# A change to a kernel

A Trainium2 kernel in raw Bass. Each change is traced through the code before it is run; then its result is given, and at the end why.

## The inputs

From the reference program:

~~~python
kernel_name = 'mk_gnn_preln_d2_gnn_r64_2385e5'
~~~

The reference program's inputs, by name, type and shape:

~~~text
x: float32 [50000, 96]
src: int32 [12500]
dst: int32 [12500]
edge_attr_96: float32 [12500, 96]
L0_gnn_W_self: float32 [96, 96]
L0_gnn_W_neigh: float32 [96, 96]
L0_gnn_b: float32 [96]
L1_gnn_W_edge: float32 [96, 96]
L1_gnn_b_edge: float32 [96]
L1_gnn_eps: float32 []
L1_gnn_W1: float32 [96, 96]
L1_gnn_b1: float32 [96]
L1_gnn_W2: float32 [96, 96]
L1_gnn_b2: float32 [96]
~~~

## The kernel

This version passes the check below. Parts that the changes do not touch are left out, as marked.

~~~python
from collections import Counter
from contextlib import ExitStack, contextmanager
import numpy as np
import concourse.bass as bass
from concourse import mybir
N_NODES = 50000
N_EDGES = 12500
H = 96
LN_EPS = 1e-5
P = 128
RING = 4
ACT_TILES = ((), (), (0, 1), (2, 3), (4, 5), (6, 7))
OWN_TILES = (8, 9)
HALF = 5
UNIT = 2 * HALF
COLS = HALF * P
K1 = H + 1
PAIRS = -(-N_NODES // (UNIT * P))
ROWS = N_NODES // (P * UNIT) * UNIT
SLOTS = -(-N_EDGES // (UNIT * P)) * UNIT * P
ETILES = SLOTS // P
EUNITS = ETILES // UNIT
CHUNKS = 2 * EUNITS
FULL_ROWS = N_EDGES // P
REST = N_EDGES - FULL_ROWS * P
MAP_ROWS = 80
BIG = 1 << 17
f32, bf16, i32 = mybir.dt.float32, mybir.dt.bfloat16, mybir.dt.int32
ALU = mybir.AluOpType
ACT = mybir.ActivationFunctionType
class Tally:
    def __init__(self):
        self.base, self.now, self.per, self.i = Counter(), Counter(), {}, None
    def at(self, name, k=1):
        fixed = self.base[name] + self.now[name] + k
        if self.i is None or not self.per.get(name):
            return fixed
        return self.i * self.per[name] + fixed
    def take(self, name, n=1):
        value = self.at(name)
        self.now[name] += n
        return value
    @contextmanager
    def loop(self, engine, times, per):
        self.base.update(self.now)
        self.now.clear()
        with engine.Fori(0, times) as i:
            self.i, self.per = i, per
            yield i
            for name, n in self.now.items():
                assert n == per.get(name, 0), (name, n, per.get(name))
        self.i, self.per = None, {}
        self.now.clear()
        for name, n in per.items():
            self.base[name] += n * times
LN_TICKS = 12
RSQRT_MAGIC = float(0x5F1FFFF9 - (1 << 22) - (1 << 30))
RSQRT_K, RSQRT_C = 0.703952253, 0.703952253 * 2.38924456
NODES_TWICE = {"F0": 6, "F1": 10, "F2": 4, "N0": 4, "N1": 4, "z1": 2, "z2": 2}
def build(nc, x, src, dst, edge_attr, w_self, w_neigh, b_self, w_edge, b_edge, eps, w1, b1, w2, b2, out):
    slot_of_node = nc.dram_tensor("slot_of_node", (N_NODES, 1), i32, kind="Internal").ap()
    x_slots = nc.dram_tensor("x_slots", (2 * EUNITS, P, UNIT * H), f32, kind="Internal").ap()
    table = [nc.dram_tensor(f"neigh_table{l}", (SLOTS, H), f32, kind="Internal").ap() for l in range(3)]
    edge_rows = nc.dram_tensor("edge_rows", (SLOTS, H), f32, kind="Internal").ap()
    with ExitStack() as ctx:
        def sb(name, shape, dt=f32):
            return ctx.enter_context(nc.sbuf_tensor(name, shape, dt))
        def sem(name):
            return ctx.enter_context(nc.semaphore(name))
        ident = sb("ident", [P, P])
        w_raw = sb("w_raw", [H, 5, H])
        WS = sb("WS", [K1, K1])
        WN = sb("WN", [K1, K1])
        WE = sb("WE", [K1, H])
        W1 = sb("W1", [K1, H])
        W1S = sb("W1S", [K1, H])
        W2 = sb("W2", [K1, H])
        eps1 = sb("eps1", [P, 1])
# ... lines 79 to 82 left out
        end_idx = sb("end_idx", [P, ETILES, 2], i32)
# ... lines 84 to 86 left out
        ering = sb("ering", [P, 2, UNIT, 2], i32)
        qring = sb("qring", [P, 2, UNIT], i32)
        R = sb("R", [P, RING, UNIT, H])
        z1 = sb("z1", [P, UNIT, K1])
        z2 = sb("z2", [P, UNIT, K1])
        ha = sb("ha", [K1, COLS])
        hb = sb("hb", [K1, COLS])
        ga = sb("ga", [K1, COLS])
        gb = sb("gb", [K1, COLS])
        state = sb("state", [K1, 2 * SLOTS])
        same = sb("same", [K1, SLOTS], bf16)
        xg = sb("xg", [P, 2, UNIT, H])
        G = sb("G", [P, 2, HALF, H])
        T = sb("T", [P, 2, HALF, H])
        S = sb("S", [K1, 2, COLS])
        rdeg = sb("rdeg", [P, ETILES])
        er = sb("er", [P, HALF, H])
        st = sb("st", [P, 2 * UNIT, 6])
        mean = sb("mean", [P, 2 * UNIT])
        diff = sb("diff", [P, 2 * UNIT])
        var = sb("var", [P, 2 * UNIT])
        rstd = sb("rstd", [P, 2 * UNIT])
        shift = sb("shift", [P, UNIT])
        F = {f"F{k}": ctx.enter_context(nc.psum_tensor(f"F{k}", [P, 1024], f32)) for k in range(3)}
        Nb = {f"N{k}": ctx.enter_context(nc.psum_tensor(f"N{k}", [P, 512], f32)) for k in range(2)}
        full = {k: sem(f"{k}_full") for k in (*F, *Nb)}
        done = {k: sem(f"{k}_done") for k in (*F, *Nb)}
        z_full = {k: sem(f"{k}_full") for k in ("z1", "z2", "z3")}
        z2_act = sem("z2_act")
        shift_ready = sem("shift_ready")
        ln_tick = sem("ln_tick")
# ... lines 118 to 122 left out
        idx_copied = sem("idx_copied")
        map_in = [sem(f"map_in{u}") for u in range(2)]
        q_in = [sem(f"q_in{u}") for u in range(2)]
        q_copied = sem("q_copied")
        pool_order = sem("pool_order")
        g_zero = [sem(f"g_zero{u}") for u in range(2)]
        g_in = [sem(f"g_in{u}") for u in range(2)]
        scanned = sem("scanned")
        deg_done = sem("deg_done")
# ... lines 132 to 147 left out
        edges_copied = sem("edges_copied")
        e_in = [sem(f"e_in{u}") for u in range(2)]
        state_copied = sem("state_copied")
        x1_tick = sem("x1_tick")
        h_mixed = sem("h_mixed")
        yo = [sem(f"yo{u}") for u in range(2)]
        def node_rows(t, pair):
            own = t[0:P * ROWS, :].rearrange("(p r) f -> p r f", p=P)
            return own[:, bass.ds(pair * UNIT, UNIT), :]
        def last_rows(t):
            return t[N_NODES - P * UNIT:N_NODES, :].rearrange("(p r) f -> p r f", p=P)
        def slot_rows(t, chunk):
            return t[bass.ds(chunk * COLS, COLS), :].rearrange("(t p) f -> p t f", p=P)
        block = ctx.enter_context(nc.Block())
        @block.sync
        def _(sp):
# ... lines 164 to 179 left out
            for m, b in ((WS, b_self), (WE, b_edge), (W1, b1), (W1S, b1), (W2, b2)):
                sp.dma_start(m[H:K1, 0:H], b.rearrange("(a f) -> a f", a=1)).then_inc(loaded_b, 16)
            sp.dma_start(eps1[:], eps.rearrange("(a f) -> a f", a=1).broadcast_to([P, 1])).then_inc(loaded_b, 16)
            dst_all = state[:, SLOTS:SLOTS + N_EDGES].bitcast(i32)
            dst_row = dst.rearrange("(a e) -> a e", a=1)
# ... lines 185 to 192 left out
            def nodes(i, k, load=True, sage=True, last=False):
                if load:
                    sp.wait_ge(y_out[k], 16 * (i + 1))
                    rows = last_rows(x) if last else node_rows(x, 4 * i + 4 + k)
                    sp.dma_start(R[:, k], rows).then_inc(x_in[k], 16)
                t.take("N1", int(sage))
                sp.wait_ge(done["N1"], t.take("N1") + 1)
                b = (k + 1) % RING
                if last and not load:
                    for j in range(RING):
                        sp.wait_ge(y_out[j], 16 * (PAIRS // RING - (j == b)))
                rows = last_rows(out) if last and not load else node_rows(out, 4 * i + 1 + k)
                sp.dma_start(rows, R[:, b]).then_inc(y_out[b], 16)
            t.take("N1")
            nodes(-1, 3, load=False)
            TURNS = PAIRS // RING - 1
# ... lines 209 to 217 left out
            with t2.loop(sp, EUNITS, {"u": 1}) as i:
                for u in range(2):
                    sp.wait_ge(xg_in[u], 16 * UNIT * t2.at("u"))
                    sp.dma_start(x_slots[bass.ds(2 * i + u, 1), :, :].rearrange("a p c -> (a p) c"),
                                 xg[:, u].rearrange("p t f -> p (t f)")).then_inc(xg_out[u], 16)
                t2.take("u")
            for l in range(3):
                with t.loop(sp, EUNITS, {"T": 2}) as i:
                    for u in range(2):
                        sp.wait_ge(t_full, t.take("T"))
                        sp.dma_start(slot_rows(table[l], 2 * i + u), T[:, u]).then_inc(t_out[u], 16)
            sp.wait_ge(t_out[0], 16 * 3 * EUNITS)
            sp.wait_ge(t_out[1], 16 * 3 * EUNITS)
            sp.wait_ge(xg_out[0], 16 * EUNITS)
            sp.wait_ge(xg_out[1], 16 * EUNITS)
            sp.wait_ge(edges_copied, 32)
            def last_loads(i, u):
                for k, j in ((0, i), (1, i + EUNITS)):
                    sp.dma_start(xg[:, 0, k * HALF:(k + 1) * HALF, :].rearrange("p t f -> p (t f)"),
                                 x_slots[bass.ds(j, 1), :, u * HALF * H:(u + 1) * HALF * H]
                                 .rearrange("a p c -> (a p) c")).then_inc(e_in[u], 16)
                sp.dma_start(T[:, 0], slot_rows(table[2], 2 * i + u)).then_inc(e_in[u], 16)
                sp.dma_start(er[:], slot_rows(edge_rows, 2 * i + u)).then_inc(e_in[u], 16)
            with t.loop(sp, EUNITS, {"N1": 4}) as i:
                for u in range(2):
                    sp.wait_ge(done["N1"], t.take("N1", 2))
                    last_loads(i, u)
            sp.wait_ge(yo[0], 16 * HALF * EUNITS)
            sp.wait_ge(yo[1], 16 * HALF * EUNITS)
        @block.gpsimd
        def _(pool):
            t = Tally()
            pool.memset(ident[:], 0.0).then_inc(consts_pool, 1)
            pool.memset(G[:], 0.0).then_inc(consts_pool, 1)
            pool.wait_ge(consts_pool, 2)
# ... lines 253 to 256 left out
            pool.wait_ge(consts_pool, 4)
            def order():
                pool.sem_inc(pool_order, 1)
            def copy_indices(to, of):
                pool.tensor_copy(to, of).then_inc(idx_copied, 1)
                pool.wait_ge(idx_copied, t.take("copy"))
                order()
            def map_unit(unit, u, first):
                if not first:
                    pool.wait_ge(map_in[u], 16 * UNIT * t.at("map", 0))
                    order()
                copy_indices(ering[:, u], end_idx[:, bass.ds(unit * UNIT, UNIT), :])
                for k in range(UNIT):
                    pool.indirect_dma_start(
                        out=slot_of_node, out_offset=bass.IndirectOffsetOnAxis(ap=ering[:, u, k, 0:1], axis=0),
                        in_=ering[:, u, k, 1:2], in_offset=None, bounds_check=N_NODES - 1,
                        oob_is_err=False).then_inc(map_in[u], 16)
            def map_lookup(unit, u):
                copy_indices(iring[:, u], x_idx[:, bass.ds(unit * UNIT, UNIT)])
                for k in range(UNIT):
                    pool.indirect_dma_start(
                        out=qring[:, u, k:k + 1], out_offset=None, in_=slot_of_node,
                        in_offset=bass.IndirectOffsetOnAxis(ap=iring[:, u, k:k + 1], axis=0),
                        bounds_check=N_NODES - 1, oob_is_err=False).then_inc(q_in[u], 16)
            def rows_unit(unit, u, first):
                if not first:
                    pool.wait_ge(xg_out[u], 16 * t.at("rows", 0))
                    order()
                    pool.wait_ge(zg_full, t.at("zg") - 2)
                    order()
                t.take("zg")
                copy_indices(iring[:, u], x_idx[:, bass.ds(unit * UNIT, UNIT)])
                for k in range(UNIT):
                    pool.indirect_dma_start(
                        out=xg[:, u, k, :], out_offset=None, in_=x,
                        in_offset=bass.IndirectOffsetOnAxis(ap=iring[:, u, k:k + 1], axis=0),
                        bounds_check=N_NODES - 1, oob_is_err=False).then_inc(xg_in[u], 16)
            pool.wait_ge(idx_ready, 3)
            pool.wait_ge(map_cleared, 16)
# ... lines 296 to 317 left out
                for u in range(2):
                    rows_unit(2 * i + 2 + u, u, False)
                t.take("rows")
            def neighbours(l, i, u):
                pool.wait_ge(g_zero[u], t.at("g"))
                order()
                copy_indices(iring[:, u, 0:HALF], q_idx[:, bass.ds((2 * i + u) * HALF, HALF)])
                for k in range(HALF):
                    pool.indirect_dma_start(
                        out=G[:, u, k, :], out_offset=None, in_=table[l],
                        in_offset=bass.IndirectOffsetOnAxis(ap=iring[:, u, k:k + 1], axis=0),
                        bounds_check=SLOTS - 1, oob_is_err=False).then_inc(g_in[u], 16)
            pool.wait_ge(q_copied, EUNITS)
            for u in range(2):
# ... lines 332 to 340 left out
            for b in range(RING):
                pool.wait_ge(y_out[b], 16 * (PAIRS // RING))
            for u in range(2):
                pool.wait_ge(t_out[u], 16 * EUNITS * 3)
            t.base["N1"] = 2 * PAIRS
            with t.loop(pool, EUNITS, {"copy": 4, "g": 1, "N1": 4}) as i:
                for u in range(2):
                    neighbours(2, i, u)
                    copy_indices(ering[:, u, 0:HALF], end_idx[:, bass.ds((2 * i + u) * HALF, HALF), :])
                    pool.wait_ge(done["N1"], t.take("N1", 2) + 2)
                    order()
                    for k in range(HALF):
                        pool.indirect_dma_start(
                            out=out, out_offset=bass.IndirectOffsetOnAxis(ap=ering[:, u, k, 0:1], axis=0),
                            in_=R[:, 2 + u, k, :], in_offset=None, bounds_check=N_NODES - 1,
                            oob_is_err=False).then_inc(yo[u], 16)
                t.take("g")
        @block.tensor
        def _(pe):
            t = Tally()
            def claim(name):
                pe.wait_ge(done[name], t.at(name))
            def fill(name, last):
                last.then_inc(full[name], 1)
                t.take(name)
            def transposes(name, z):
                for k in range(HALF):
                    last = nc.tensor.transpose(F[name][0:z.shape[2], k * P:(k + 1) * P], z[:, k, :], ident[:])
                fill(name, last)
            def wide(name, w, h, rows, more=()):
                for lo, n in ((0, 512), (512, COLS - 512)):
                    tiles = [k for k in range(HALF) if lo <= k * P < lo + n] if more else []
                    last = nc.tensor.matmul(F[name][0:rows, lo:lo + n], w, h[:, lo:lo + n] if not callable(h)
                                            else h(lo, n), start=True, stop=True)
                    for k in tiles:
                        last = nc.tensor.matmul(F[name][0:H, k * P:(k + 1) * P], more[k], ident[:],
                                                start=False, stop=True, skip_group_check=True)
                fill(name, last)
            def tall(name, h, w, width):
                for k in range(HALF):
                    last = nc.tensor.matmul(Nb[name][:, k * width:(k + 1) * width], h[:, k * P:(k + 1) * P], w,
                                            start=True, stop=True)
                fill(name, last)
            pe.wait_ge(consts_pool, 3)
            pe.wait_ge(loaded_w, 16 * 5)
            claim("F0")
            for n in range(5):
                last = nc.tensor.transpose(F["F0"][0:H, n * H:(n + 1) * H], w_raw[:, n, :],
                                           ident[0:H, 0:H])
            fill("F0", last)
            pe.wait_ge(rows_ready, 1)
            claim("N0")
            for k in range(3):
                last = nc.tensor.transpose(Nb["N0"][:, k * ETILES:(k + 1) * ETILES], rows_f[:, k, :],
                                           ident[0:ETILES, 0:ETILES])
            fill("N0", last)
            pe.wait_ge(weights_sb, 1)
            pe.wait_ge(loaded_b, 16 * 6)
            pe.wait_ge(consts_dve, 3)
            def nodes(first, second):
                if first:
                    pe.wait_ge(z_full["z1"], t.take("z1"))
                    claim("F0")
                    transposes("F0", z1[:, 0:HALF, :])
# ... lines 405 to 414 left out
                if second:
                    pe.wait_ge(z2_act, t.at("z2"))
                    pe.wait_ge(z_full["z2"], t.at("z2"))
                    t.take("z2")
                    claim("F2")
# ... lines 420 to 442 left out
            with t.loop(pe, EUNITS, {"F2": 4, "zg": 2}):
                for u in range(2):
                    pe.wait_ge(zg_full, t.take("zg"))
                    for half in range(2):
                        claim("F2")
                        transposes("F2", z1[:, half * HALF:(half + 1) * HALF, :])
            for l in range(3):
                def columns(side, c):
                    return lambda lo, n: state[:, bass.ds(side * SLOTS + c * COLS + lo, n)]
                pe.wait_ge(done["F2"], t.at("F2", 0) + 1)
                with t.loop(pe, EUNITS, {"F0": 2 * (l > 0), "N0": 2, "F1": 2 * (l < 2), "scan": 2, "T": 2,
                                         "g": int(l > 0)}) as i:
                    for u in range(2):
                        c = 2 * i + u
                        if l:
                            pe.wait_ge(g_in[u], 16 * HALF * t.at("g"))
                            claim("F0")
                            wide("F0", WS[:], columns(0, c), K1, [G[:, u, k, :] for k in range(HALF)])
                        pe.wait_ge(scanned, t.take("scan"))
                        claim("N0")
                        tall("N0", S[:, u], WN[:], K1)
                        if l < 2:
                            pe.wait_ge(t_full, t.take("T"))
                            claim("F1")
                            wide("F1", WS[:], columns(1, c), K1, [T[:, u, k, :] for k in range(HALF)])
                        else:
                            t.take("T")
                    t.take("g", int(l > 0))
            with t.loop(pe, EUNITS, {"F0": 2, "F1": 4, "F2": 4, "N0": 2, "N1": 4, "z3": 2, "hc": 2, "mix": 2,
                                     "e": 1}) as i:
                for u in range(2):
                    pe.wait_ge(state_copied, t.take("hc"))
                    claim("N0")
                    tall("N0", ha, WS[:, 0:H], H)
                    claim("N1")
                    tall("N1", hb, WS[:, 0:H], H)
                    pe.wait_ge(e_in[u], 16 * 4 * t.at("e"))
                    claim("F2")
                    transposes("F2", er[:, :, :])
                    pe.wait_ge(z_full["z3"], t.take("z3"))
                    claim("F0")
                    transposes("F0", z2[:, 0:HALF, :])
                    claim("F1")
                    transposes("F1", z2[:, HALF:UNIT, :])
                    claim("F2")
                    pe.wait_ge(done["F0"], t.at("F0"))
                    for lo, n in ((0, 512), (512, COLS - 512)):
                        nc.tensor.matmul(F["F2"][0:H, lo:lo + n], WE[:], ga[:, lo:lo + n], start=True, stop=False)
                        last = nc.tensor.matmul(F["F2"][0:H, lo:lo + n], ident[0:H, 0:H], ha[0:H, lo:lo + n],
                                                start=False, stop=True)
                    fill("F2", last)
                    pe.wait_ge(h_mixed, t.take("mix"))
                    claim("F1")
                    wide("F1", W1[:], gb, H)
                    claim("F1")
                    claim("N1")
                    tall("N1", gb, W2[:], H)
                t.take("e")
        @block.scalar
        def _(act):
            t = Tally()
            for name in F:
                act.sem_inc(done[name], 1)
            def drain(name, to, rows, relu=True):
                act.wait_ge(full[name], t.take(name))
                nc.scalar.activation(to, F[name][0:rows, 0:COLS], ACT.Relu if relu else ACT.Copy)\
                    .then_inc(done[name], 1)
            act.wait_ge(full["F0"], t.take("F0"))
            act.wait_ge(consts_dve, 3)
            for n, (m, w) in enumerate(((WS, 0), (WN, 1), (WE, 2), (W1, 3), (W2, 4))):
                last = nc.scalar.activation(m[0:H, 0:H], F["F0"][0:H, w * H:(w + 1) * H], ACT.Copy)
            last = nc.scalar.activation(W1S[0:H, :], F["F0"][0:H, 3 * H:4 * H], ACT.Copy)
            last.then_inc(done["F0"], 1)
            def normalise(rows, tiles):
                for k in tiles:
                    last = nc.scalar.activation(z2[:, k, 0:H], rows[:, k, :], ACT.Identity,
                                                bias=shift[:, k:k + 1], scale=rstd[:, k:k + 1])
                return last
            def nodes(b, first, second):
                for n, tiles in enumerate(ACT_TILES):
                    if first:
                        name, to = (("F0", ha), ("F1", hb))[n % 2]
                        drain(name, to[:], K1)
                    if second and tiles:
                        if not any(ACT_TILES[:n]):
                            act.wait_ge(shift_ready, t.take("shift"))
                        last = normalise(R[:, b], tiles)
                        if not any(ACT_TILES[n + 1:]):
                            last.then_inc(z2_act, 1)
                if second:
                    drain("F2", ga[:], K1)
# ... lines 534 to 542 left out
            with t.loop(act, EUNITS, {"F2": 4}) as i:
                for k in range(4):
                    if k == 0:
                        act.wait_ge(same_ready, 1)
                    drain("F2", state[:, bass.ds((4 * i + k) * COLS, COLS)], K1)
            for l in range(3):
                with t.loop(act, EUNITS, {"F0": 2 * (l > 0), "F1": 2 * (l < 2)}) as i:
                    for u in range(2):
# ... lines 551 to 553 left out
                        if l < 2:
                            drain("F1", state[:, bass.ds(SLOTS + c * COLS, COLS)], K1)
            act.wait_ge(done["F0"], t.at("F0", 0) + 1)
            act.wait_ge(done["F1"], t.at("F1", 0) + 1)
            t.base["N1"] = 2 * PAIRS
            with t.loop(act, EUNITS, {"F0": 2, "F1": 4, "F2": 4, "N1": 4}) as i:
                for u in range(2):
                    c = 2 * i + u
                    act.wait_ge(done["N1"], t.take("N1", 2))
                    nc.scalar.activation(ha[:], state[:, bass.ds(c * COLS, COLS)], ACT.Copy)
                    nc.scalar.activation(hb[:], state[:, bass.ds(SLOTS + c * COLS, COLS)], ACT.Copy)\
                        .then_inc(state_copied, 1)
                    drain("F2", ga[0:H, :], H, relu=False)
                    drain("F0", ha[:], K1)
                    drain("F1", hb[:], K1)
                    drain("F2", ga[0:H, :], H)
                    drain("F1", gb[0:H, :], H)
        @block.vector
        def _(dve):
            t = Tally()
# ... lines 574 to 587 left out
            nc.vector.memset(WS[:], 0.0)
            nc.vector.memset(same[:], 0.0).then_inc(consts_dve, 1)
            dve.wait_ge(consts_dve, 2)
            nc.vector.memset(WN[H:K1, H:K1], 1.0)
            nc.vector.memset(WS[H:K1, H:K1], 1.0).then_inc(consts_dve, 1)
            dve.wait_ge(done["F0"], 2)
            dve.wait_ge(loaded_b, 16 * 6)
            nc.vector.tensor_scalar(eps1[:], eps1[:], 1.0, None, ALU.add).then_inc(dve_prep, 1)
            dve.wait_ge(dve_prep, 1)
            nc.vector.tensor_scalar(W1S[0:H, :], W1S[0:H, :], eps1[0:H, :], None, ALU.mult).then_inc(weights_sb, 1)
            dve.wait_ge(loaded_rows, 16 * 6)
            nc.vector.tensor_copy(rows_f[:, 0, :], rows_i[:, 0, :])
            nc.vector.tensor_scalar(rows_f[:, 1, :], rows_i[:, 1, :], float(N_NODES - 1), None, ALU.min)
            nc.vector.tensor_tensor(cont[:], rows_i[:, 1, :], rows_i[:, 2, :], ALU.is_equal).then_inc(dve_prep, 1)
            dve.wait_ge(dve_prep, 2)
            nc.vector.tensor_scalar(cont[:], cont[:], float(BIG), None, ALU.mult).then_inc(dve_prep, 1)
            dve.wait_ge(dve_prep, 3)
            nc.vector.tensor_tensor(rows_f[:, 2, :], cont[:], rows_i[:, 1, :], ALU.add).then_inc(rows_ready, 1)
            dve.wait_ge(full["N0"], t.take("N0"))
            dve.wait_ge(consts_pool, 4)
            idx_t = Nb["N0"]
# ... lines 609 to 612 left out
            dve.sem_inc(done["N0"], 1)
# ... lines 614 to 617 left out
            def tick(last):
                last.then_inc(ln_tick, 1)
                dve.wait_ge(ln_tick, t.take("ln"))
            def statistics(rows, col):
                for k in range(UNIT):
                    last = nc.vector.bn_stats(st[:, col + k, :], rows[:, k, :])
                return last
            def moments(c):
                nc.vector.tensor_tensor(mean[:, c], st[:, c, 1], st[:, c, 4], ALU.add)
                nc.vector.tensor_tensor(diff[:, c], st[:, c, 1], st[:, c, 4], ALU.subtract)
                tick(nc.vector.scalar_tensor_tensor(out=var[:, c], in0=st[:, c, 2], scalar=H * LN_EPS,
                                                    in1=st[:, c, 5], op0=ALU.add, op1=ALU.add))
                nc.vector.tensor_scalar(mean[:, c], mean[:, c], 0.5, None, ALU.mult)
                tick(nc.vector.scalar_tensor_tensor(out=diff[:, c], in0=diff[:, c], scalar=-0.125, in1=diff[:, c],
                                                    op0=ALU.mult, op1=ALU.mult))
                tick(nc.vector.scalar_tensor_tensor(out=var[:, c], in0=var[:, c], scalar=-0.5 / H,
                                                    in1=diff[:, c], op0=ALU.mult, op1=ALU.add))
                tick(nc.vector.tensor_scalar(rstd[:, c].bitcast(i32), var[:, c].bitcast(i32), -0.5, RSQRT_MAGIC,
                                             ALU.mult, ALU.add))
                tick(nc.vector.scalar_tensor_tensor(out=diff[:, c], in0=var[:, c], scalar=3.0 * RSQRT_K,
                                                    in1=rstd[:, c], op0=ALU.mult, op1=ALU.mult))
                tick(nc.vector.tensor_tensor(diff[:, c], diff[:, c], rstd[:, c], ALU.mult))
                tick(nc.vector.scalar_tensor_tensor(out=rstd[:, c], in0=diff[:, c], scalar=1.5 * RSQRT_C,
                                                    in1=rstd[:, c], op0=ALU.add, op1=ALU.mult))
                tick(nc.vector.scalar_tensor_tensor(out=diff[:, c], in0=var[:, c], scalar=1.0 / 2.25,
                                                    in1=rstd[:, c], op0=ALU.mult, op1=ALU.mult))
                tick(nc.vector.tensor_tensor(diff[:, c], diff[:, c], rstd[:, c], ALU.mult))
                tick(nc.vector.scalar_tensor_tensor(out=diff[:, c], in0=diff[:, c], scalar=5.0 / 3.0,
                                                    in1=diff[:, c], op0=ALU.add, op1=ALU.mult))
                tick(nc.vector.scalar_tensor_tensor(out=rstd[:, c], in0=diff[:, c], scalar=1.25,
                                                    in1=rstd[:, c], op0=ALU.add, op1=ALU.mult))
            def normalise(rows, z, col, tiles=range(UNIT)):
                for k in tiles:
                    last = nc.vector.tensor_scalar(z[:, k, 0:H], rows[:, k, :], mean[:, col + k:col + k + 1],
                                                   rstd[:, col + k:col + k + 1], ALU.subtract, ALU.mult)
                return last
            def layernorm(rows, z):
                tick(statistics(rows, UNIT))
                moments(slice(UNIT, 2 * UNIT))
                return normalise(rows, z, UNIT)
            def add_rows(name, to, rows):
                dve.wait_ge(full[name], t.take(name))
                nc.vector.tensor_tensor(to, rows, Nb[name][:, 0:HALF * H].rearrange("p (t f) -> p t f", f=H),
                                        ALU.add).then_inc(done[name], 1)
# ... lines 662 to 722 left out
            def messages(l, c, u, first):
                if l:
                    dve.wait_ge(done["F0"], t.take("F0") + 1)
                scan(c, u, state[:, bass.ds(c * COLS, COLS)])
                if l:
                    nc.vector.memset(G[:, u], 0.0).then_inc(g_zero[u], 1)
                dve.wait_ge(full["N0"], t.take("N0"))
                sums = Nb["N0"][:, 0:HALF * K1].rearrange("p (t f) -> p t f", f=K1)
                if l == 0:
                    nc.vector.reciprocal(rdeg[:, bass.ds(c * HALF, HALF)], sums[:, :, H]).then_inc(deg_done, 1)
                    dve.wait_ge(deg_done, t.take("deg"))
                if not first:
                    dve.wait_ge(t_out[u], 16 * t.at("t_out", 0))
                    dve.wait_ge(full["F1"], t.at("F1", 0) - 1)
                t.take("F1", int(l < 2))
                nc.vector.tensor_tensor(T[:, u], sums[:, :, 0:H],
                                        rdeg[:, bass.ds(c * HALF, HALF)].unsqueeze(2).broadcast_to([P, HALF, H]),
                                        ALU.mult).then_inc(t_full, 1)
                dve.wait_ge(t_full, t.take("T"))
                dve.sem_inc(done["N0"], 1)
            t.take("F0")
            t.take("F0", 3 * PAIRS)
            for l in range(3):
# ... lines 746 to 753 left out
                with t.loop(dve, EUNITS - start, per) as i:
                    for u in range(2):
                        messages(l, 2 * i + 2 * start + u, u, False)
                    t.take("t_out")
            dve.wait_ge(y_out[2], 16 * (PAIRS // RING))
            dve.wait_ge(y_out[3], 16 * (PAIRS // RING))
            def last(c, u, first):
                dve.wait_ge(e_in[u], 16 * 4 * t.at("e"))
                add_rows("N0", xg[:, 0, lo], xg[:, 0, lo])
                add_rows("N1", xg[:, 0, hi], xg[:, 0, hi])
                dve.wait_ge(done["N1"], t.at("N1", 0) + 1)
                dve.wait_ge(g_in[u], 16 * HALF * (2 * EUNITS + t.at("e")))
                nc.vector.tensor_tensor(xg[:, 0, lo], xg[:, 0, lo], G[:, u], ALU.add)
                nc.vector.tensor_tensor(xg[:, 0, hi], xg[:, 0, hi], T[:, 0], ALU.add).then_inc(x1_tick, 1)
                dve.wait_ge(x1_tick, t.take("x1"))
                nc.vector.memset(G[:, u], 0.0).then_inc(g_zero[u], 1)
                layernorm(xg[:, 0], z2).then_inc(z_full["z3"], 1)
                dve.wait_ge(done["F2"], t.take("F2", 2) + 2)
                scan_rows(c, u)
                dve.wait_ge(done["F1"], t.take("F1", 2) + 1)
                dve.wait_ge(scanned, t.at("scan", 0))
                nc.vector.scalar_tensor_tensor(out=gb[0:H, :], in0=hb[0:H, :], scalar=eps1[0:H, :],
                                               in1=S[0:H, u], op0=ALU.mult, op1=ALU.add).then_inc(h_mixed, 1)
                if not first:
                    dve.wait_ge(yo[u], 16 * HALF * t.at("e", 0))
                add_rows("N1", R[:, 2 + u, lo], xg[:, 0, hi])
            def scan_rows(c, u):
                dve.wait_ge(scanned, t.at("scan", 0))
                nc.vector.tensor_tensor_scan(S[0:H, u], same[0:H, bass.ds(c * COLS, COLS)], ga[0:H, :],
                                             S[0:H, 1 - u, COLS - 1:COLS], ALU.mult, ALU.add)\
                    .then_inc(scanned, 1)
                t.take("scan")
            per = {"e": 1, "N0": 2, "N1": 4, "x1": 2, "ln": 2 * LN_TICKS, "F2": 4, "F1": 4, "scan": 2}
            for u in range(2):
                last(u, u, True)
            t.take("e")
            with t.loop(dve, EUNITS - 1, per) as i:
                for u in range(2):
                    last(2 * i + 2 + u, u, False)
                t.take("e")
_INS = ["x", "src", "dst", "edge_attr_96", "L0_gnn_W_self", "L0_gnn_W_neigh", "L0_gnn_b", "L1_gnn_W_edge",
        "L1_gnn_b_edge", "L1_gnn_eps", "L1_gnn_W1", "L1_gnn_b1", "L1_gnn_W2", "L1_gnn_b2"]
def kernel(**inputs):
    import concourse.bacc as bacc
    from concourse.bass_utils import run_bass_kernel_spmd
    nc = bacc.Bacc("TRN2", target_bir_lowering=False, num_devices=1)
    arrays, args = {}, []
    for name in _INS:
        a = np.ascontiguousarray(inputs[name])
        if a.ndim == 0:
            a = a.reshape(1)
        arrays["in_" + name] = a
        args.append(nc.dram_tensor("in_" + name, a.shape, mybir.dt.from_np(a.dtype), kind="ExternalInput").ap())
    out = nc.dram_tensor("out", (N_NODES, H), f32, kind="ExternalOutput").ap()
    (x, src, dst, edge_attr, w_self, w_neigh, b, w_edge, b_edge, eps, w1, b1, w2, b2) = args
    build(nc, x, src, dst, edge_attr, w_self, w_neigh, b, w_edge, b_edge, eps, w1, b1, w2, b2, out)
    return run_bass_kernel_spmd(nc, [arrays], core_ids=[0]).results[0]["out"]
~~~

## The check

Each version is built for the chip and then run in the instruction-level simulator with its race detector on. The run must end, and the outputs must be finite and agree with the reference within bounds. A version can fail by a data race, a semaphore race, a deadlock, NaN or inf, wrong values, a read of memory that it has not written, or a refusal by the build. The simulator fills memory that was never written with NaN and refuses most reads of bytes that still belong to an earlier tile. The race detector takes semaphore waits and drains, with what follows from them, as order. Queue order serves between TensorE's matmuls and transposes, except in the row-tile case below; on another engine it does not order a compute instruction's write after an earlier compute instruction's read, whatever the distance. It also counts as data races, when nothing orders them, two engines on one PSUM bank and 32-partition quadrant, reads included; two matmuls from different row tiles of one tiling mode into one bank and quadrant; and two Pool instructions in which different Q7 cores both read or both write the same 16 partitions, the cores being counted from each operand's start partition. A wait on an engine's compute instruction covers its earlier compute instructions. Most reads of SBUF or PSUM bytes last written under another tensor's name are refused, padding included.

## Change 1, to the kernel above

~~~diff
--- before.py
+++ after.py
@@ -8,6 +8,7 @@
 H = 96
 LN_EPS = 1e-5
 P = 128
+LAST_ACT = range(5)
 RING = 4
 ACT_TILES = ((), (), (0, 1), (2, 3), (4, 5), (6, 7))
 OWN_TILES = (8, 9)
@@ -56,6 +57,8 @@
 LN_TICKS = 12
 RSQRT_MAGIC = float(0x5F1FFFF9 - (1 << 22) - (1 << 30))
 RSQRT_K, RSQRT_C = 0.703952253, 0.703952253 * 2.38924456
+N1_LAST = 2 * PAIRS
+F2_LAST = 2 * PAIRS + 4 * EUNITS
 NODES_TWICE = {"F0": 6, "F1": 10, "F2": 4, "N0": 4, "N1": 4, "z1": 2, "z2": 2}
 def build(nc, x, src, dst, edge_attr, w_self, w_neigh, b_self, w_edge, b_edge, eps, w1, b1, w2, b2, out):
     slot_of_node = nc.dram_tensor("slot_of_node", (N_NODES, 1), i32, kind="Internal").ap()
@@ -100,7 +103,7 @@
         T = sb("T", [P, 2, HALF, H])
         S = sb("S", [K1, 2, COLS])
         rdeg = sb("rdeg", [P, ETILES])
-        er = sb("er", [P, HALF, H])
+        er = sb("er", [P, 2, HALF, H])
         st = sb("st", [P, 2 * UNIT, 6])
         mean = sb("mean", [P, 2 * UNIT])
         diff = sb("diff", [P, 2 * UNIT])
@@ -111,7 +114,7 @@
         Nb = {f"N{k}": ctx.enter_context(nc.psum_tensor(f"N{k}", [P, 512], f32)) for k in range(2)}
         full = {k: sem(f"{k}_full") for k in (*F, *Nb)}
         done = {k: sem(f"{k}_done") for k in (*F, *Nb)}
-        z_full = {k: sem(f"{k}_full") for k in ("z1", "z2", "z3")}
+        z_full = {k: sem(f"{k}_full") for k in ("z1", "z2")}
         z2_act = sem("z2_act")
         shift_ready = sem("shift_ready")
         ln_tick = sem("ln_tick")
@@ -125,6 +128,7 @@
         q_in = [sem(f"q_in{u}") for u in range(2)]
         q_copied = sem("q_copied")
         pool_order = sem("pool_order")
+        act_order = sem("act_order")
         g_zero = [sem(f"g_zero{u}") for u in range(2)]
         g_in = [sem(f"g_in{u}") for u in range(2)]
         scanned = sem("scanned")
@@ -148,7 +152,6 @@
         edges_copied = sem("edges_copied")
         e_in = [sem(f"e_in{u}") for u in range(2)]
         state_copied = sem("state_copied")
-        x1_tick = sem("x1_tick")
         h_mixed = sem("h_mixed")
         yo = [sem(f"yo{u}") for u in range(2)]
         def node_rows(t, pair):
@@ -231,17 +234,24 @@
             sp.wait_ge(xg_out[0], 16 * EUNITS)
             sp.wait_ge(xg_out[1], 16 * EUNITS)
             sp.wait_ge(edges_copied, 32)
-            def last_loads(i, u):
-                for k, j in ((0, i), (1, i + EUNITS)):
-                    sp.dma_start(xg[:, 0, k * HALF:(k + 1) * HALF, :].rearrange("p t f -> p (t f)"),
+            def last_loads(turn, u, n1=None):
+                if n1 is not None:
+                    sp.wait_ge(done["N1"], n1)
+                for k, j in ((0, turn), (1, turn + EUNITS)):
+                    sp.dma_start(xg[:, u, k * HALF:(k + 1) * HALF, :].rearrange("p t f -> p (t f)"),
                                  x_slots[bass.ds(j, 1), :, u * HALF * H:(u + 1) * HALF * H]
                                  .rearrange("a p c -> (a p) c")).then_inc(e_in[u], 16)
-                sp.dma_start(T[:, 0], slot_rows(table[2], 2 * i + u)).then_inc(e_in[u], 16)
-                sp.dma_start(er[:], slot_rows(edge_rows, 2 * i + u)).then_inc(e_in[u], 16)
-            with t.loop(sp, EUNITS, {"N1": 4}) as i:
-                for u in range(2):
-                    sp.wait_ge(done["N1"], t.take("N1", 2))
-                    last_loads(i, u)
+                sp.dma_start(T[:, u], slot_rows(table[2], 2 * turn + u)).then_inc(e_in[u], 16)
+                if n1 is not None:
+                    sp.wait_ge(full["F2"], F2_LAST + 1 + 2 * (2 * turn + u - 2))
+                sp.dma_start(er[:, u], slot_rows(edge_rows, 2 * turn + u)).then_inc(e_in[u], 16)
+            last_loads(0, 0)
+            last_loads(0, 1)
+            last_loads(1, 0, N1_LAST + 2)
+            last_loads(1, 1, N1_LAST + 1 + 2)
+            with t.loop(sp, EUNITS - 2, {}) as i:
+                for u in range(2):
+                    last_loads(i + 2, u, N1_LAST + 1 + 2 * (2 * i + 2 + u))
             sp.wait_ge(yo[0], 16 * HALF * EUNITS)
             sp.wait_ge(yo[1], 16 * HALF * EUNITS)
         @block.gpsimd
@@ -318,8 +328,8 @@
                 for u in range(2):
                     rows_unit(2 * i + 2 + u, u, False)
                 t.take("rows")
-            def neighbours(l, i, u):
-                pool.wait_ge(g_zero[u], t.at("g"))
+            def neighbours(l, i, u, back=0):
+                pool.wait_ge(g_zero[u], t.at("g", 1 + back))
                 order()
                 copy_indices(iring[:, u, 0:HALF], q_idx[:, bass.ds((2 * i + u) * HALF, HALF)])
                 for k in range(HALF):
@@ -342,19 +352,31 @@
                 pool.wait_ge(y_out[b], 16 * (PAIRS // RING))
             for u in range(2):
                 pool.wait_ge(t_out[u], 16 * EUNITS * 3)
-            t.base["N1"] = 2 * PAIRS
-            with t.loop(pool, EUNITS, {"copy": 4, "g": 1, "N1": 4}) as i:
-                for u in range(2):
-                    neighbours(2, i, u)
-                    copy_indices(ering[:, u, 0:HALF], end_idx[:, bass.ds((2 * i + u) * HALF, HALF), :])
-                    pool.wait_ge(done["N1"], t.take("N1", 2) + 2)
-                    order()
-                    for k in range(HALF):
-                        pool.indirect_dma_start(
-                            out=out, out_offset=bass.IndirectOffsetOnAxis(ap=ering[:, u, k, 0:1], axis=0),
-                            in_=R[:, 2 + u, k, :], in_offset=None, bounds_check=N_NODES - 1,
-                            oob_is_err=False).then_inc(yo[u], 16)
+            def scatter(turn, u, final=False):
+                copy_indices(ering[:, u, 0:HALF], end_idx[:, bass.ds((2 * turn + u) * HALF, HALF), :])
+                pool.wait_ge(done["N1"], N1_LAST + 1 + 2 * (2 * turn + u) + (2 if final else 3))
+                order()
+                for k in range(HALF):
+                    pool.indirect_dma_start(
+                        out=out, out_offset=bass.IndirectOffsetOnAxis(ap=ering[:, u, k, 0:1], axis=0),
+                        in_=R[:, 2 + u, k, :], in_offset=None, bounds_check=N_NODES - 1,
+                        oob_is_err=False).then_inc(yo[u], 16)
+            neighbours(2, 0, 0)
+            neighbours(2, 0, 1)
+            t.take("g")
+            neighbours(2, 1, 0)
+            with t.loop(pool, EUNITS - 2, {"copy": 4, "g": 1}) as i:
                 t.take("g")
+                neighbours(2, i + 1, 1, -1)
+                scatter(i, 0)
+                neighbours(2, i + 2, 0)
+                scatter(i, 1)
+            t.take("g")
+            neighbours(2, EUNITS - 1, 1, -1)
+            scatter(EUNITS - 2, 0)
+            scatter(EUNITS - 2, 1)
+            scatter(EUNITS - 1, 0)
+            scatter(EUNITS - 1, 1, final=True)
         @block.tensor
         def _(pe):
             t = Tally()
@@ -376,10 +398,13 @@
                         last = nc.tensor.matmul(F[name][0:H, k * P:(k + 1) * P], more[k], ident[:],
                                                 start=False, stop=True, skip_group_check=True)
                 fill(name, last)
-            def tall(name, h, w, width):
+            def tall(name, h, w, width, rows=None):
+                if rows is not None:
+                    nc.tensor.matmul(Nb[name][:, 0:HALF * width], ident[:], rows.rearrange("p t f -> p (t f)"),
+                                     start=True, stop=True)
                 for k in range(HALF):
                     last = nc.tensor.matmul(Nb[name][:, k * width:(k + 1) * width], h[:, k * P:(k + 1) * P], w,
-                                            start=True, stop=True)
+                                            start=rows is None, stop=True, skip_group_check=rows is not None)
                 fill(name, last)
             pe.wait_ge(consts_pool, 3)
             pe.wait_ge(loaded_w, 16 * 5)
@@ -446,9 +471,9 @@
                     for half in range(2):
                         claim("F2")
                         transposes("F2", z1[:, half * HALF:(half + 1) * HALF, :])
+            def columns(side, c):
+                return lambda lo, n: state[:, bass.ds(side * SLOTS + c * COLS + lo, n)]
             for l in range(3):
-                def columns(side, c):
-                    return lambda lo, n: state[:, bass.ds(side * SLOTS + c * COLS + lo, n)]
                 pe.wait_ge(done["F2"], t.at("F2", 0) + 1)
                 with t.loop(pe, EUNITS, {"F0": 2 * (l > 0), "N0": 2, "F1": 2 * (l < 2), "scan": 2, "T": 2,
                                          "g": int(l > 0)}) as i:
@@ -468,43 +493,60 @@
                         else:
                             t.take("T")
                     t.take("g", int(l > 0))
-            with t.loop(pe, EUNITS, {"F0": 2, "F1": 4, "F2": 4, "N0": 2, "N1": 4, "z3": 2, "hc": 2, "mix": 2,
-                                     "e": 1}) as i:
-                for u in range(2):
+            def last_step(turn, u, a, b, c):
+                if a:
                     pe.wait_ge(state_copied, t.take("hc"))
+                    pe.wait_ge(g_in[u], 16 * HALF * (2 * EUNITS + turn + 1))
                     claim("N0")
-                    tall("N0", ha, WS[:, 0:H], H)
+                    tall("N0", ha, WS[:, 0:H], H, G[:, u])
+                if c:
+                    claim("F1")
                     claim("N1")
-                    tall("N1", hb, WS[:, 0:H], H)
-                    pe.wait_ge(e_in[u], 16 * 4 * t.at("e"))
-                    claim("F2")
-                    transposes("F2", er[:, :, :])
-                    pe.wait_ge(z_full["z3"], t.take("z3"))
+                    tall("N1", gb, W2[:], H)
+                if a:
+                    pe.wait_ge(e_in[u], 16 * 4 * (turn + 1))
+                    claim("N1")
+                    tall("N1", hb, WS[:, 0:H], H, T[:, u])
+                if b:
+                    pe.wait_ge(z2_act, t.take("z2"))
+                    pe.wait_ge(z_full["z2"], t.at("z2", 0))
                     claim("F0")
                     transposes("F0", z2[:, 0:HALF, :])
                     claim("F1")
                     transposes("F1", z2[:, HALF:UNIT, :])
                     claim("F2")
                     pe.wait_ge(done["F0"], t.at("F0"))
+                    h = columns(0, 2 * turn + u - 1)
                     for lo, n in ((0, 512), (512, COLS - 512)):
                         nc.tensor.matmul(F["F2"][0:H, lo:lo + n], WE[:], ga[:, lo:lo + n], start=True, stop=False)
-                        last = nc.tensor.matmul(F["F2"][0:H, lo:lo + n], ident[0:H, 0:H], ha[0:H, lo:lo + n],
+                        last = nc.tensor.matmul(F["F2"][0:H, lo:lo + n], ident[0:K1, 0:H], h(lo, n),
                                                 start=False, stop=True)
                     fill("F2", last)
+                if a:
+                    claim("F2")
+                    transposes("F2", er[:, u])
+                if b:
                     pe.wait_ge(h_mixed, t.take("mix"))
                     claim("F1")
                     wide("F1", W1[:], gb, H)
-                    claim("F1")
-                    claim("N1")
-                    tall("N1", gb, W2[:], H)
-                t.take("e")
+            for turn in range(2):
+                for u in range(2):
+                    last_step(turn, u, True, turn + u > 0, turn > 0)
+            with t.loop(pe, EUNITS - 2, {"F0": 2, "F1": 4, "F2": 4, "N0": 2, "N1": 4, "z2": 2, "hc": 2,
+                                         "mix": 2}) as i:
+                for u in range(2):
+                    last_step(i + 2, u, True, True, True)
+            last_step(EUNITS, 0, False, True, True)
+            last_step(EUNITS, 1, False, False, True)
         @block.scalar
         def _(act):
             t = Tally()
             for name in F:
                 act.sem_inc(done[name], 1)
-            def drain(name, to, rows, relu=True):
+            def drain(name, to, rows, relu=True, order=False):
                 act.wait_ge(full[name], t.take(name))
+                if order:
+                    act.sem_inc(act_order, 1)
                 nc.scalar.activation(to, F[name][0:rows, 0:COLS], ACT.Relu if relu else ACT.Copy)\
                     .then_inc(done[name], 1)
             act.wait_ge(full["F0"], t.take("F0"))
@@ -555,19 +597,38 @@
                             drain("F1", state[:, bass.ds(SLOTS + c * COLS, COLS)], K1)
             act.wait_ge(done["F0"], t.at("F0", 0) + 1)
             act.wait_ge(done["F1"], t.at("F1", 0) + 1)
-            t.base["N1"] = 2 * PAIRS
-            with t.loop(act, EUNITS, {"F0": 2, "F1": 4, "F2": 4, "N1": 4}) as i:
-                for u in range(2):
-                    c = 2 * i + u
-                    act.wait_ge(done["N1"], t.take("N1", 2))
-                    nc.scalar.activation(ha[:], state[:, bass.ds(c * COLS, COLS)], ACT.Copy)
-                    nc.scalar.activation(hb[:], state[:, bass.ds(SLOTS + c * COLS, COLS)], ACT.Copy)\
-                        .then_inc(state_copied, 1)
+            def copy_states(q):
+                nc.scalar.activation(ha[:], state[:, bass.ds(q * COLS, COLS)], ACT.Copy)
+                nc.scalar.activation(hb[:], state[:, bass.ds(SLOTS + q * COLS, COLS)], ACT.Copy)\
+                    .then_inc(state_copied, 1)
+            def last_step(turn, u, a, b, more=True):
+                q = 2 * turn + u
+                if b:
+                    drain("F0", state[:, bass.ds((q - 1) * COLS, COLS)], K1)
+                    drain("F1", state[:, bass.ds(SLOTS + (q - 1) * COLS, COLS)], K1)
+                    drain("F2", state[0:H, bass.ds((q - 1) * COLS, COLS)], H, order=True)
+                if a:
                     drain("F2", ga[0:H, :], H, relu=False)
-                    drain("F0", ha[:], K1)
-                    drain("F1", hb[:], K1)
-                    drain("F2", ga[0:H, :], H)
+                    act.wait_ge(full["N1"], t.take("N1", 2))
+                    if more:
+                        copy_states(q + 1)
+                    act.wait_ge(shift_ready, t.take("shift"))
+                    normalise(R[:, u], LAST_ACT).then_inc(z2_act, 1)
+                if b:
                     drain("F1", gb[0:H, :], H)
+            copy_states(0)
+            t.base["N1"] = N1_LAST
+            last_step(0, 0, True, False)
+            t.base["N1"] = N1_LAST - 1
+            last_step(0, 1, True, True)
+            last_step(1, 0, True, True)
+            last_step(1, 1, True, True)
+            with t.loop(act, EUNITS - 3, {"F0": 2, "F1": 4, "F2": 4, "N1": 4, "shift": 2}) as i:
+                for u in range(2):
+                    last_step(i + 2, u, True, True)
+            last_step(EUNITS - 1, 0, True, True)
+            last_step(EUNITS - 1, 1, True, True, more=False)
+            last_step(EUNITS, 0, False, True)
         @block.vector
         def _(dve):
             t = Tally()
@@ -757,40 +818,49 @@
                     t.take("t_out")
             dve.wait_ge(y_out[2], 16 * (PAIRS // RING))
             dve.wait_ge(y_out[3], 16 * (PAIRS // RING))
-            def last(c, u, first):
-                dve.wait_ge(e_in[u], 16 * 4 * t.at("e"))
-                add_rows("N0", xg[:, 0, lo], xg[:, 0, lo])
-                add_rows("N1", xg[:, 0, hi], xg[:, 0, hi])
-                dve.wait_ge(done["N1"], t.at("N1", 0) + 1)
-                dve.wait_ge(g_in[u], 16 * HALF * (2 * EUNITS + t.at("e")))
-                nc.vector.tensor_tensor(xg[:, 0, lo], xg[:, 0, lo], G[:, u], ALU.add)
-                nc.vector.tensor_tensor(xg[:, 0, hi], xg[:, 0, hi], T[:, 0], ALU.add).then_inc(x1_tick, 1)
-                dve.wait_ge(x1_tick, t.take("x1"))
-                nc.vector.memset(G[:, u], 0.0).then_inc(g_zero[u], 1)
-                layernorm(xg[:, 0], z2).then_inc(z_full["z3"], 1)
-                dve.wait_ge(done["F2"], t.take("F2", 2) + 2)
-                scan_rows(c, u)
-                dve.wait_ge(done["F1"], t.take("F1", 2) + 1)
-                dve.wait_ge(scanned, t.at("scan", 0))
-                nc.vector.scalar_tensor_tensor(out=gb[0:H, :], in0=hb[0:H, :], scalar=eps1[0:H, :],
-                                               in1=S[0:H, u], op0=ALU.mult, op1=ALU.add).then_inc(h_mixed, 1)
-                if not first:
-                    dve.wait_ge(yo[u], 16 * HALF * t.at("e", 0))
-                add_rows("N1", R[:, 2 + u, lo], xg[:, 0, hi])
-            def scan_rows(c, u):
-                dve.wait_ge(scanned, t.at("scan", 0))
-                nc.vector.tensor_tensor_scan(S[0:H, u], same[0:H, bass.ds(c * COLS, COLS)], ga[0:H, :],
-                                             S[0:H, 1 - u, COLS - 1:COLS], ALU.mult, ALU.add)\
-                    .then_inc(scanned, 1)
-                t.take("scan")
-            per = {"e": 1, "N0": 2, "N1": 4, "x1": 2, "ln": 2 * LN_TICKS, "F2": 4, "F1": 4, "scan": 2}
-            for u in range(2):
-                last(u, u, True)
-            t.take("e")
-            with t.loop(dve, EUNITS - 1, per) as i:
-                for u in range(2):
-                    last(2 * i + 2 + u, u, False)
-                t.take("e")
+            def last_step(turn, u, a, b, c, reused=True):
+                if a:
+                    dve.wait_ge(e_in[u], 16 * 4 * (turn + 1))
+                    add_rows("N0", R[:, u, lo], xg[:, u, lo])
+                if c:
+                    if reused:
+                        dve.wait_ge(yo[u], 16 * HALF * (turn - 1))
+                    add_rows("N1", R[:, 2 + u, lo], R[:, u, hi])
+                if a:
+                    add_rows("N1", R[:, u, hi], xg[:, u, hi])
+                    nc.vector.memset(G[:, u], 0.0).then_inc(g_zero[u], 1)
+                    dve.wait_ge(done["N1"], t.at("N1", 0) + 1)
+                    tick(statistics(R[:, u], 0))
+                    dve.wait_ge(z2_act, t.take("z2_act"))
+                    moments(slice(0, UNIT))
+                    nc.vector.scalar_tensor_tensor(out=shift[:], in0=mean[:, 0:UNIT], scalar=-1.0,
+                                                   in1=rstd[:, 0:UNIT], op0=ALU.mult, op1=ALU.mult)\
+                        .then_inc(shift_ready, 1)
+                if b:
+                    q = 2 * turn + u - 1
+                    dve.wait_ge(done["F2"], t.take("F2", 1) + 1)
+                    dve.wait_ge(scanned, t.at("scan", 0))
+                    nc.vector.tensor_tensor_scan(S[0:H, 1 - u], same[0:H, bass.ds(q * COLS, COLS)],
+                                                 state[0:H, bass.ds(q * COLS, COLS)], S[0:H, u, COLS - 1:COLS],
+                                                 ALU.mult, ALU.add).then_inc(scanned, 1)
+                    dve.wait_ge(scanned, t.take("scan"))
+                    dve.wait_ge(done["F1"], t.take("F1", 2) + 1)
+                    nc.vector.scalar_tensor_tensor(out=gb[0:H, :], in0=state[0:H, bass.ds(SLOTS + q * COLS, COLS)],
+                                                   scalar=eps1[0:H, :], in1=S[0:H, 1 - u], op0=ALU.mult,
+                                                   op1=ALU.add).then_inc(h_mixed, 1)
+                if a:
+                    t.take("F2", 1)
+                    own = [k for k in range(UNIT) if k not in LAST_ACT]
+                    normalise(R[:, u], z2, 0, own).then_inc(z_full["z2"], 1)
+            for turn in range(2):
+                for u in range(2):
+                    last_step(turn, u, True, turn + u > 0, turn > 0, reused=False)
+            with t.loop(dve, EUNITS - 2, {"N0": 2, "N1": 4, "ln": 2 * LN_TICKS, "F2": 4, "F1": 4, "scan": 2,
+                                          "z2_act": 2}) as i:
+                for u in range(2):
+                    last_step(i + 2, u, True, True, True)
+            last_step(EUNITS, 0, False, True, True)
+            last_step(EUNITS, 1, False, False, True)
 _INS = ["x", "src", "dst", "edge_attr_96", "L0_gnn_W_self", "L0_gnn_W_neigh", "L0_gnn_b", "L1_gnn_W_edge",
         "L1_gnn_b_edge", "L1_gnn_eps", "L1_gnn_W1", "L1_gnn_b1", "L1_gnn_W2", "L1_gnn_b2"]
 def kernel(**inputs):
~~~

### Trace

1. Inventory.
- Constants `LAST_ACT`, `N1_LAST`, `F2_LAST`.
- `er` doubles, a growth of 1920 B per partition. `z3` and `x1_tick` go; `act_order` arrives.
- SP: `last_loads` uses slot u of `xg`, `T`, `er`, with prefetch and new waits.
- Pool: `neighbours` gains `back`; `scatter` is split off and lags.
- PE: `tall` may add `rows` through `ident`; `last_step` is pipelined; h is read from `state`.
- ScalarE: `copy_states`, drains into `state`, part of the normalise.
- VectorE: `last_step` with x1 in `R[:, u]`, scan input from `state`, moments in columns 0..9.

2. Sizes: SLOTS=12800, EUNITS=10, PAIRS=40, COLS=640. The printed SBUF tensors sum to about 194 KB and the unseen index rows are small, so space holds below 208 KiB. Let chunk q = 2*turn+u, 0..19, with steps 0..21.

3. N1 counts. At the phase start full is 80 and done is 81. VectorE increments are step 0 a → 82, step 1 a → 83, step 2 c → 84 and a → 85, so for s≥2 c gives 80+2s and a gives 81+2s. SP for q=2 waits 82 (a of 0), q=3 waits 83, q=4 waits 81+4=85 (a of 2), and q=19 waits 81+34=115 (a of 17). Each means that `xg[:, u]` and `T[:, u]` of q-2 have been read, because `add_rows` waited for PE's full. These are exact.

4. `er` reuse. Full F2 starts at 80+40=120. Step 0 er gives 121, step 1 mm 122 and er 123, so er(q)=121+2q. The SP wait `F2_LAST + 1 + 2 * (2 * turn + u - 2)` is er(q-2). Closed.

5. Can the unguarded `last_loads(0, 0)` and `(0, 1)` overwrite live bytes? `xg` readers are the x_slots stores (`xg_out` waited) and VectorE before its layer work. `T` readers are stores (`t_out` at 480) and PE in l<2, which precede the last T writes. The `t_out` wait carries all of these.

6. Does VectorE wait for the node stores from `R[:, 0]` and `R[:, 1]`? It prints waits only for y_out[2] and [3]. SP's final node turn has `sp.wait_ge(y_out[j], 16 * (PAIRS // RING - (j == b)))`; the last pair is 39, so b=3 and slots 0..2 are waited in full. SP issues the e_in DMAs later, and VectorE waits on `e_in[u]` before its first write of `R[:, u]`. That closes it.

7. Scatter. Chunk q lands at c of step q+2, done 84+2q, which is the wait 81+2q+3. Chunk 19 lands at step 21, where step 20 had no a: 121 = 81+38+2, the `final` case. The `yo[u]` wait 80*(turn-1) covers scatters 0..turn-2; at step 20 it is 720, nine scatters.

8. Pool g counts, with B the base: trip 0 waits B+1 as before, `neighbours(2, 1, 0)` B+2. Loop trip i: slot 1 gets i+B+1+1+0=B+2+i for turn i+1; slot 0 gets B+3+i for turn i+2. Tail: base B+9, take, B+10 for turn 9. `copy` is 4 per trip. Overwriting `ering[:, u]` after the earlier scatter: another `copy_indices` with its wait always lies between, even at the tail (scatter(8,1) between scatter(8,0) and scatter(9,0)).

9. Deadlock walk. Pool trip 0: neighbours(1,1) needs step 1 a; scatter(0,0) needs step 2 c, whose gather was issued earlier; neighbours(2,0) needs step 2 a; scatter(0,1) needs step 3 c. Step 4 needs yo[0]=80 and gather (2,0), both issued. Within a step PE fills N0, N1c, N1a; VectorE issues the shift before waiting F2; ScalarE drains F0, F1, F2, F2, then normalises, then drains F1. PE's z2 wait concerns the previous chunk. No cycle is seen.

10. PE `tall` with rows: ident [128,128] against 480 columns, start=True, fills one bank; five start=False matmuls add onto set bits in queue order. The Trainium skill's PSUM page states that accumulation rule. The values are rows + h·WS, as the old VectorE adds produced. G is zeroed only after full N1, which follows the N0 read.

11. `ident[0:K1, 0:H]` against `h(lo, n)`: row 96 of ident is zero in those columns. Is row 96 of state finite? The F0 drain writes K1 rows of z2's transpose, including the constant column as the old code used. PE waits `done["F0"]` first. Closed.

12. ScalarE N1: step 0 waits 81; base 79 with now 2 gives 82 for step 1, then 84, 86; loop first 88, step 18 116 = full of a (80+2s). So `ha`/`hb` overwrites follow both PE reads. Turns 2..8, then 18, 19, 20: all chunks are covered; `more=False` stops chunk 20. Before `copy_states(0)`, old PE reads of ha and hb precede the F2 and F0 fills already waited for.

13. State rewriting: chunk q-1 was copied at step q-2 with `state_copied`, which PE waits before the fills that lead to F0 of step q. The F2 drain over it follows PE's identity read via full F2, and the scan waits done F2. VectorE F2: base 120, step 0 take, step 1 takes 122 and waits 123, exact; step 2 waits 125. F1 follows the same pattern with 2 per step.

14. Is VectorE's c read of `R[:, u, hi]` ordered before the a write of it? Full N1 for a needs PE's `claim("N1")`, hence c's done increment. Closed. ScalarE's read of `R[:, u]` at q is covered by the z2_act wait in step q+1, before the write in step q+2.

15. gb: the mix write follows full N1c of the same step (PE's W2 read of the old gb). PE's `claim("F1")` precedes that W2 read. z2: ScalarE rewrites after full F0/F1, VectorE after done F1. S slot 1-u matches chunk q-1, and scan waits surround it.

16. Ticks: one for statistics and eleven in moments make 12. z2_act should first be waited at 40 in VectorE; the `nodes` lines that set that tally are left out (partly left out, as is `scan`). shift and z2 on the other engines would begin at 41 by the same counting. Nothing printed contradicts it.

17. Weighing: no fault was found. The riskiest new access is the VectorE write of `R[:, 0]` while node stores might read it, closed by SP's y_out loop carried through e_in. The remaining doubt is the unseen z2_act and shift tallies. The forecast is a pass.

Verdict before the run: it passes the check (chance of passing: 85 in 100).

### Result

The version failed with a data race.

~~~text
RaceCondition: Single-core race (core 0)
WRITE(ering) without proper synchronization with prior op READ(ering) that updates yo0 to 16, but this WRITE only waited on yo0 >= 0.
Prior Instruction I-1175 :  PL DMACopy out=[dt.float32@out_set:[[96, 50000], [1, 96]]] in=[dt.float32@R_set+1920:[[3840, 128], [1, 96]], dt.int32@ering_set:[[40, 128], [1, 1]], R[Pool_val_49999_1173]] queue=qPoolDynamic mode=Copy oob_is_err=False cce_op=AluOpType.bypass single_packet=False ant_dge_precooked=False  update:S[yo0]+=16
Current Instruction I-1152 :  PL TensorCopy out=[dt.int32@ering_set:[[40, 128], [1, 10]]] in=[dt.int32@end_idx_set:R[Pool_tmp_1161][[200, 128], [1, 10]]]  update:S[idx_copied]++1
~~~

## Trying a fix

The prior line is the first scatter DMA of `scatter(0, 0)`, which reads `ering` slot 0 and raises `yo0` to 16. The current line is the ten-element `TensorCopy` into the same slot in `scatter(1, 0)`, which knows only `yo0` >= 0. Step 8 took the wait in `copy_indices` as cover, but it orders only copies. The old loop passed by ring order: an N1 wait between two uses of a slot proved that a gather issued after the scatter had landed. The lagged order breaks this. `scatter(0, 1)` waits for 84 + 2, step 3, while the gather after `scatter(0, 0)` is chunk 4, consumed in step 4. Before overwriting slot u, Pool must know that scatters 0..turn-1 completed: `yo[u]` at 80 * turn. Placing this inside `scatter` covers both slots and the tail.

~~~diff
--- before.py
+++ after.py
@@ -354,4 +354,6 @@
                 pool.wait_ge(t_out[u], 16 * EUNITS * 3)
             def scatter(turn, u, final=False):
+                pool.wait_ge(yo[u], 16 * HALF * turn)
+                order()
                 copy_indices(ering[:, u, 0:HALF], end_idx[:, bass.ds((2 * turn + u) * HALF, HALF), :])
                 pool.wait_ge(done["N1"], N1_LAST + 1 + 2 * (2 * turn + u) + (2 if final else 3))
~~~

Each scatter adds 16 * 5 to `yo[u]`, so 80 * turn is exactly the earlier uses of the slot: 0 in trip 0, 640 and 720 in the tail. The next increments are issued by Pool after this wait, so the count is unambiguous. Pool waits only on its own issued DMAs, which adds no cycle. `iring` is already covered by `g_zero` after `g_in`. The remaining risk is a second race or a left-out tally, such as `z2_act`. Chance of passing: 82 in 100.

The patched version passed the check.

The run confirms that the added `yo[u]` wait removes the reported race and that no second fault stood behind it; the patched version was not run on a chip. It cures the fault in both slots and in the tail. The wait at 0 in trip 0 orders nothing. What it gives up is the freedom to copy the next indices of a slot while that slot's previous scatter is in flight. The count 80 * turn covers only the earlier scatters to `out` from the slot. `map_unit` used `ering[:, u]` before them, on `map_in[u]`, and the added wait does not cover those uses.

## Why change 1 failed

The governing rule is the stated check: it takes semaphore waits and drains, with what follows from them, as order, so a scatter's read of its offsets needs a wait or an explicit drain that covers it before Pool's copy overwrites them. Before the change the cover was indirect: the N1 wait followed VectorE's wait on `g_in` for a gather that Pool issued after the scatter. Harm on a chip is unclear and not run: it turns on when an indirect DMA reads its offsets, and index copies that Pool waits for lie between.

The trace in hindsight. Step 8 went wrong. It closed the reuse of `ering[:, u]` because "another `copy_indices` with its wait always lies between". That wait is `pool.wait_ge(idx_copied, t.take("copy"))`, while the scatter completes on another semaphore: `.then_inc(yo[u], 16)`. That the scatter had finished reading its offsets was assumed, unchecked.

Step 7 had the needed numbers. It found the `yo[u]` wait on VectorE at 80*(turn-1), first 80 at turn 2. Setting this beside the copy in `scatter(1, 0)`, before which Pool's latest N1 wait is reached in VectorE's turn 1, would have shown that Pool cannot inherit it. Step 9 even placed the first such wait at step 4, but used it only for deadlock. Step 17's "no fault was found" falls with step 8. The N1, `er` and `g_zero` counts of steps 3, 4 and 8 recount correctly. The doubt over the z2_act and shift tallies had no bearing on this failure, and the patched version passed with them untouched.

To carry over. When a change lags a DMA behind other work, look for a wait that covers that DMA, most plainly one on its own completion semaphore, before each reuse of its index buffer as well as its data buffer. A wait on the issuing engine's compute copies does not supply it.
